# Splitting the per-state dBx product of the Mamba scan into two column halves on the vector engine, with a semaphore for each half

A Trainium2 kernel in raw Bass, reviewed for correctness before it was run.

## The reference

~~~python
import numpy as np
import jax
import jax.numpy as jnp
def _softmax(x, axis=-1):
    return jax.nn.softmax(x, axis=axis)
def _gelu(x):
    return jax.nn.gelu(x, approximate=True)
def _silu(x):
    return jax.nn.silu(x)
def _sigmoid(x):
    return jax.nn.sigmoid(x)
def _layernorm(x, axis=-1, eps=1e-05):
    m = jnp.mean(x, axis=axis, keepdims=True)
    v = jnp.var(x, axis=axis, keepdims=True)
    return (x - m) / jnp.sqrt(v + eps)
def _scatter_add(tgt, idx, src, axis=0):
    return tgt.at[idx].add(src)
def _segment_sum(src, seg, n):
    return jax.ops.segment_sum(src, seg, n)
kernel_name = 'mk_sandwich_d1_jaxref_r4_8b419f'
def setup_inputs(seed: int=0):
    np.random.seed(seed)
    _w = jnp.asarray
    def _L0_attn_setup():
        import jax, jax.numpy as jnp
        import numpy as np
        D_MODEL = 256
        D_STATE = 16
        D_CONV = 4
        EXPAND = 2
        D_INNER = EXPAND * D_MODEL
        DT_RANK = (D_MODEL + 15) // 16
        BATCH, SEQ_LEN = (2, 512)
        LN_EPS = 1e-05
        def _silu(v):
            return v * jax.nn.sigmoid(v)
        def _selective_scan(x, delta, A, B, C, Dp):
            b, L, d_inner = x.shape
            d_state = A.shape[1]
            xT = jnp.swapaxes(x, 0, 1)
            dT = jnp.swapaxes(delta, 0, 1)
            BT = jnp.swapaxes(B, 0, 1)
            CT = jnp.swapaxes(C, 0, 1)
            def step(h, inp):
                x_t, d_t, B_t, C_t = inp
                dA = jnp.exp(d_t[:, :, None] * A[None, :, :])
                h = dA * h + (d_t * x_t)[:, :, None] * B_t[:, None, :]
                y_t = jnp.einsum('bds,bs->bd', h, C_t)
                return (h, y_t)
            h0 = jnp.zeros((b, d_inner, d_state), x.dtype)
            _, yT = jax.lax.scan(step, h0, (xT, dT, BT, CT))
            y = jnp.swapaxes(yT, 0, 1)
            return y + x * Dp[None, None, :]
        if __name__ == '__main__':
            out = reference(**setup_inputs())
            print(out.shape, out.dtype)
        key = jax.random.key(seed)
        ks = jax.random.split(key, 10)
        s = lambda n: 1.0 / np.sqrt(n)
        x = jax.random.normal(ks[0], (BATCH, SEQ_LEN, D_MODEL), dtype=jnp.float32)
        norm_g = jnp.ones((D_MODEL,), jnp.float32)
        norm_b = jnp.zeros((D_MODEL,), jnp.float32)
        in_proj_w = jax.random.normal(ks[1], (2 * D_INNER, D_MODEL), jnp.float32) * s(D_MODEL)
        conv_w = jax.random.normal(ks[2], (D_INNER, D_CONV), jnp.float32) * s(D_CONV)
        conv_b = jax.random.normal(ks[3], (D_INNER,), jnp.float32) * 0.02
        x_proj_w = jax.random.normal(ks[4], (DT_RANK + 2 * D_STATE, D_INNER), jnp.float32) * s(D_INNER)
        dt_proj_w = jax.random.normal(ks[5], (D_INNER, DT_RANK), jnp.float32) * s(DT_RANK)
        dt_proj_b = jax.random.normal(ks[6], (D_INNER,), jnp.float32) * 0.02
        log_A = jnp.broadcast_to(jnp.log(jnp.arange(1, D_STATE + 1, dtype=jnp.float32))[None, :], (D_INNER, D_STATE))
        Dp = jnp.ones((D_INNER,), jnp.float32)
        out_proj_w = jax.random.normal(ks[7], (D_MODEL, D_INNER), jnp.float32) * s(D_INNER)
        return {'x': x, 'norm_g': norm_g, 'norm_b': norm_b, 'in_proj_w': in_proj_w, 'conv_w': conv_w, 'conv_b': conv_b, 'x_proj_w': x_proj_w, 'dt_proj_w': dt_proj_w, 'dt_proj_b': dt_proj_b, 'log_A': log_A, 'Dp': Dp, 'out_proj_w': out_proj_w}
    _L0_attn_in = _L0_attn_setup()
    def _L0_ffn_setup():
        import jax, jax.numpy as jnp
        import numpy as np
        D_MODEL = 256
        NHEAD = 16
        HEAD_DIM = D_MODEL // NHEAD
        FF = 512
        NUM_EXPERTS = 8
        EPS = 1e-05
        def _ln(x, g, b):
            m = x.mean(-1, keepdims=True)
            v = ((x - m) ** 2).mean(-1, keepdims=True)
            return (x - m) / jnp.sqrt(v + EPS) * g + b
        def _attention(src, Wq, bq, Wk, bk, Wv, bv, Wo, bo):
            B, T, d = src.shape
            scale = HEAD_DIM ** (-0.5)
            q = (src @ Wq + bq).reshape(B, T, NHEAD, HEAD_DIM)
            k = (src @ Wk + bk).reshape(B, T, NHEAD, HEAD_DIM)
            v = (src @ Wv + bv).reshape(B, T, NHEAD, HEAD_DIM)
            scores = jnp.einsum('bqhd,bkhd->bhqk', q, k) * scale
            probs = jax.nn.softmax(scores, axis=-1)
            out = jnp.einsum('bhqk,bkhd->bqhd', probs, v).reshape(B, T, d)
            return out @ Wo + bo
        def _moe(x, gW, gb, W1, b1, W2, b2):
            B, T, d = x.shape
            xf = x.reshape(-1, d)
            gates = jax.nn.softmax(xf @ gW + gb, axis=-1)
            top2_scores, top2_idx = jax.lax.top_k(gates, 2)
            w = (jax.nn.one_hot(top2_idx, NUM_EXPERTS, dtype=xf.dtype) * top2_scores[..., None]).sum(1)
            h = jax.nn.relu(jnp.einsum('nd,edf->enf', xf, W1) + b1[:, None, :])
            y = jnp.einsum('enf,efd->end', h, W2) + b2[:, None, :]
            out = jnp.einsum('ne,end->nd', w, y)
            return out.reshape(B, T, d)
        key = jax.random.key(seed)
        ks = jax.random.split(key, 12)
        s = 0.02
        d, f, E = (D_MODEL, FF, NUM_EXPERTS)
        return {'src': jax.random.normal(ks[0], (8, 128, d), dtype=jnp.float32), 'Wq': jax.random.normal(ks[1], (d, d), dtype=jnp.float32) * s, 'bq': jnp.zeros((d,), jnp.float32), 'Wk': jax.random.normal(ks[2], (d, d), dtype=jnp.float32) * s, 'bk': jnp.zeros((d,), jnp.float32), 'Wv': jax.random.normal(ks[3], (d, d), dtype=jnp.float32) * s, 'bv': jnp.zeros((d,), jnp.float32), 'Wo': jax.random.normal(ks[4], (d, d), dtype=jnp.float32) * s, 'bo': jnp.zeros((d,), jnp.float32), 'gW': jax.random.normal(ks[5], (d, E), dtype=jnp.float32) * s, 'gb': jnp.zeros((E,), jnp.float32), 'W1': jax.random.normal(ks[6], (E, d, f), dtype=jnp.float32) * s, 'b1': jnp.zeros((E, f), jnp.float32), 'W2': jax.random.normal(ks[7], (E, f, d), dtype=jnp.float32) * s, 'b2': jnp.zeros((E, d), jnp.float32), 'ln1_g': jnp.ones((d,), jnp.float32), 'ln1_b': jnp.zeros((d,), jnp.float32), 'ln2_g': jnp.ones((d,), jnp.float32), 'ln2_b': jnp.zeros((d,), jnp.float32)}
    _L0_ffn_in = _L0_ffn_setup()
    _d = {'L0_attn_x': _L0_attn_in['x'], 'L0_attn_norm_g': _L0_attn_in['norm_g'], 'L0_attn_norm_b': _L0_attn_in['norm_b'], 'L0_attn_in_proj_w': _L0_attn_in['in_proj_w'], 'L0_attn_conv_w': _L0_attn_in['conv_w'], 'L0_attn_conv_b': _L0_attn_in['conv_b'], 'L0_attn_x_proj_w': _L0_attn_in['x_proj_w'], 'L0_attn_dt_proj_w': _L0_attn_in['dt_proj_w'], 'L0_attn_dt_proj_b': _L0_attn_in['dt_proj_b'], 'L0_attn_log_A': _L0_attn_in['log_A'], 'L0_attn_Dp': _L0_attn_in['Dp'], 'L0_attn_out_proj_w': _L0_attn_in['out_proj_w'], 'L0_ffn_Wq': _L0_ffn_in['Wq'], 'L0_ffn_bq': _L0_ffn_in['bq'], 'L0_ffn_Wk': _L0_ffn_in['Wk'], 'L0_ffn_bk': _L0_ffn_in['bk'], 'L0_ffn_Wv': _L0_ffn_in['Wv'], 'L0_ffn_bv': _L0_ffn_in['bv'], 'L0_ffn_Wo': _L0_ffn_in['Wo'], 'L0_ffn_bo': _L0_ffn_in['bo'], 'L0_ffn_gW': _L0_ffn_in['gW'], 'L0_ffn_gb': _L0_ffn_in['gb'], 'L0_ffn_W1': _L0_ffn_in['W1'], 'L0_ffn_b1': _L0_ffn_in['b1'], 'L0_ffn_W2': _L0_ffn_in['W2'], 'L0_ffn_b2': _L0_ffn_in['b2'], 'L0_ffn_ln1_g': _L0_ffn_in['ln1_g'], 'L0_ffn_ln1_b': _L0_ffn_in['ln1_b'], 'L0_ffn_ln2_g': _L0_ffn_in['ln2_g'], 'L0_ffn_ln2_b': _L0_ffn_in['ln2_b']}
    _x0 = _d['L0_attn_x']
    _d['L0_attn_x'] = jax.random.normal(jax.random.fold_in(jax.random.key(seed), 1), (1, 4096, 256), dtype=_x0.dtype)
    del _x0
    return _d
def reference(L0_attn_x, L0_attn_norm_g, L0_attn_norm_b, L0_attn_in_proj_w, L0_attn_conv_w, L0_attn_conv_b, L0_attn_x_proj_w, L0_attn_dt_proj_w, L0_attn_dt_proj_b, L0_attn_log_A, L0_attn_Dp, L0_attn_out_proj_w, L0_ffn_Wq, L0_ffn_bq, L0_ffn_Wk, L0_ffn_bk, L0_ffn_Wv, L0_ffn_bv, L0_ffn_Wo, L0_ffn_bo, L0_ffn_gW, L0_ffn_gb, L0_ffn_W1, L0_ffn_b1, L0_ffn_W2, L0_ffn_b2, L0_ffn_ln1_g, L0_ffn_ln1_b, L0_ffn_ln2_g, L0_ffn_ln2_b):
    def _L0_attn_ref(x, norm_g, norm_b, in_proj_w, conv_w, conv_b, x_proj_w, dt_proj_w, dt_proj_b, log_A, Dp, out_proj_w):
        import jax, jax.numpy as jnp
        import numpy as np
        D_MODEL = 256
        D_STATE = 16
        D_CONV = 4
        EXPAND = 2
        D_INNER = EXPAND * D_MODEL
        DT_RANK = (D_MODEL + 15) // 16
        BATCH, SEQ_LEN = (2, 512)
        LN_EPS = 1e-05
        def _silu(v):
            return v * jax.nn.sigmoid(v)
        def _selective_scan(x, delta, A, B, C, Dp):
            b, L, d_inner = x.shape
            d_state = A.shape[1]
            xT = jnp.swapaxes(x, 0, 1)
            dT = jnp.swapaxes(delta, 0, 1)
            BT = jnp.swapaxes(B, 0, 1)
            CT = jnp.swapaxes(C, 0, 1)
            def step(h, inp):
                x_t, d_t, B_t, C_t = inp
                dA = jnp.exp(d_t[:, :, None] * A[None, :, :])
                h = dA * h + (d_t * x_t)[:, :, None] * B_t[:, None, :]
                y_t = jnp.einsum('bds,bs->bd', h, C_t)
                return (h, y_t)
            h0 = jnp.zeros((b, d_inner, d_state), x.dtype)
            _, yT = jax.lax.scan(step, h0, (xT, dT, BT, CT))
            y = jnp.swapaxes(yT, 0, 1)
            return y + x * Dp[None, None, :]
        if __name__ == '__main__':
            out = reference(**setup_inputs())
            print(out.shape, out.dtype)
        residual = x
        mu = jnp.mean(x, axis=-1, keepdims=True)
        var = jnp.mean((x - mu) ** 2, axis=-1, keepdims=True)
        xn = (x - mu) * jax.lax.rsqrt(var + LN_EPS) * norm_g + norm_b
        xz = jnp.einsum('bld,ed->ble', xn, in_proj_w)
        x_ssm, z = jnp.split(xz, 2, axis=-1)
        L = x.shape[1]
        xpad = jnp.pad(x_ssm, ((0, 0), (D_CONV - 1, 0), (0, 0)))
        conv = sum((xpad[:, k:k + L, :] * conv_w[None, None, :, k] for k in range(D_CONV))) + conv_b
        x_ssm = _silu(conv)
        xp = jnp.einsum('bld,ed->ble', x_ssm, x_proj_w)
        dt, B, C = jnp.split(xp, [DT_RANK, DT_RANK + D_STATE], axis=-1)
        delta = jax.nn.softplus(jnp.einsum('blr,dr->bld', dt, dt_proj_w) + dt_proj_b)
        A = -jnp.exp(log_A)
        y = _selective_scan(x_ssm, delta, A, B, C, Dp)
        y = y * _silu(z)
        out = jnp.einsum('ble,de->bld', y, out_proj_w)
        return out + residual
    def _L0_ffn_ref(src, Wq, bq, Wk, bk, Wv, bv, Wo, bo, gW, gb, W1, b1, W2, b2, ln1_g, ln1_b, ln2_g, ln2_b):
        import jax, jax.numpy as jnp
        import numpy as np
        D_MODEL = 256
        NHEAD = 16
        HEAD_DIM = D_MODEL // NHEAD
        FF = 512
        NUM_EXPERTS = 8
        EPS = 1e-05
        def _ln(x, g, b):
            m = x.mean(-1, keepdims=True)
            v = ((x - m) ** 2).mean(-1, keepdims=True)
            return (x - m) / jnp.sqrt(v + EPS) * g + b
        def _attention(src, Wq, bq, Wk, bk, Wv, bv, Wo, bo):
            B, T, d = src.shape
            scale = HEAD_DIM ** (-0.5)
            q = (src @ Wq + bq).reshape(B, T, NHEAD, HEAD_DIM)
            k = (src @ Wk + bk).reshape(B, T, NHEAD, HEAD_DIM)
            v = (src @ Wv + bv).reshape(B, T, NHEAD, HEAD_DIM)
            scores = jnp.einsum('bqhd,bkhd->bhqk', q, k) * scale
            probs = jax.nn.softmax(scores, axis=-1)
            out = jnp.einsum('bhqk,bkhd->bqhd', probs, v).reshape(B, T, d)
            return out @ Wo + bo
        def _moe(x, gW, gb, W1, b1, W2, b2):
            B, T, d = x.shape
            xf = x.reshape(-1, d)
            gates = jax.nn.softmax(xf @ gW + gb, axis=-1)
            top2_scores, top2_idx = jax.lax.top_k(gates, 2)
            w = (jax.nn.one_hot(top2_idx, NUM_EXPERTS, dtype=xf.dtype) * top2_scores[..., None]).sum(1)
            h = jax.nn.relu(jnp.einsum('nd,edf->enf', xf, W1) + b1[:, None, :])
            y = jnp.einsum('enf,efd->end', h, W2) + b2[:, None, :]
            out = jnp.einsum('ne,end->nd', w, y)
            return out.reshape(B, T, d)
        attn_out = _attention(src, Wq, bq, Wk, bk, Wv, bv, Wo, bo)
        x = _ln(src + attn_out, ln1_g, ln1_b)
        ff = _moe(x, gW, gb, W1, b1, W2, b2)
        return _ln(x + ff, ln2_g, ln2_b)
    x = L0_attn_x
    x = x + _layernorm(_L0_attn_ref(_layernorm(x, axis=-1), L0_attn_norm_g, L0_attn_norm_b, L0_attn_in_proj_w, L0_attn_conv_w, L0_attn_conv_b, L0_attn_x_proj_w, L0_attn_dt_proj_w, L0_attn_dt_proj_b, L0_attn_log_A, L0_attn_Dp, L0_attn_out_proj_w), axis=-1)
    x = x + _layernorm(_L0_ffn_ref(_layernorm(x, axis=-1), L0_ffn_Wq, L0_ffn_bq, L0_ffn_Wk, L0_ffn_bk, L0_ffn_Wv, L0_ffn_bv, L0_ffn_Wo, L0_ffn_bo, L0_ffn_gW, L0_ffn_gb, L0_ffn_W1, L0_ffn_b1, L0_ffn_W2, L0_ffn_b2, L0_ffn_ln1_g, L0_ffn_ln1_b, L0_ffn_ln2_g, L0_ffn_ln2_b), axis=-1)
    return x
_drawn_inputs = setup_inputs
def setup_inputs(seed=0):
    import zlib
    import numpy as np
    out = dict(_drawn_inputs(seed))
    spreads = {'L0_attn_norm_g': (1.0, 0.2),
     'L0_attn_norm_b': (0.0, 0.1),
     'L0_attn_Dp': (1.0, 0.2),
     'L0_ffn_bq': (0.0, 0.8),
     'L0_ffn_bk': (0.0, 0.8),
     'L0_ffn_bv': (0.0, 0.795),
     'L0_ffn_bo': (0.0, 0.1),
     'L0_ffn_gb': (0.0, 0.8),
     'L0_ffn_b1': (0.0, 0.8),
     'L0_ffn_b2': (0.0, 0.8),
     'L0_ffn_ln1_g': (1.0, 0.2),
     'L0_ffn_ln1_b': (0.0, 0.1),
     'L0_ffn_ln2_g': (1.0, 0.2),
     'L0_ffn_ln2_b': (0.0, 0.1)}
    factors = {'L0_attn_conv_b': 6.753,
     'L0_attn_dt_proj_b': 8.0,
     'L0_ffn_Wq': 8.0,
     'L0_ffn_Wk': 8.0,
     'L0_ffn_Wv': 8.0,
     'L0_ffn_Wo': 5.354,
     'L0_ffn_gW': 5.108,
     'L0_ffn_W1': 7.495,
     'L0_ffn_W2': 6.008}
    for name, (base, spread) in spreads.items():
        noise = np.random.default_rng([zlib.crc32(name.encode()), seed]).standard_normal(out[name].shape)
        drawn = base * np.exp(spread * noise) if base else spread * noise
        out[name] = jnp.asarray(drawn.astype(out[name].dtype))
    for name, factor in factors.items():
        out[name] = (out[name] * factor).astype(out[name].dtype)
    return out
~~~

## The kernel before

This version passed the check below.

Parts that the change does not touch are left out, as marked.

~~~python
from contextlib import ExitStack
import numpy as np
import concourse.bass as bass
from concourse import mybir
F32 = mybir.dt.float32
BF16 = mybir.dt.bfloat16
ALU = mybir.AluOpType
ACT = mybir.ActivationFunctionType
X = mybir.AxisListType.X
P = 128
T = 4096
D = 256
KT = D // P
CH = 512
NCH = T // CH
TT = CH // P
DI = 512
CT = DI // P
NS = 16
R = 16
TAPS = 4
XP = R + 2 * NS
H = 16
HD = D // H
NE = 8
FF = 512
FT = FF // P
EPS = 1e-5
TERMS = 6
KR = TERMS * HD
SPLITS = 3
VW = 32
NB = H * NCH
NT = T // P
UNITS = NT // 2
# ... lines 36 to 39 left out
class Scratch:
    def __init__(self, nc):
        self.x1 = nc.dram_tensor("x1_scratch", (T, D), F32).ap()
        self.src = nc.dram_tensor("src_scratch", (T, D), F32).ap()
        self.v = nc.dram_tensor("v_scratch", (T, D), F32).ap()
        self.q = nc.dram_tensor("q_scratch", (SPLITS, D, T), BF16).ap()
        self.k = nc.dram_tensor("k_scratch", (SPLITS, D, T), BF16).ap()
        self.attn = nc.dram_tensor("attn_scratch", (T, D), F32).ap()
def settled(engine, sem, value):
    engine.wait_ge(sem, value)
def inverse_deviations(nc, pool, sems, n, mv, powers, met):
    _, var_ready, rstd_ready, rstd, eps_added = sems
    settled(pool, *met)
    pool.wait_ge(var_ready, n)
    nc.gpsimd.tensor_tensor(rstd[:, :], mv[:, :, 1], powers[:, 0, :], ALU.add).then_inc(eps_added, 1)
    settled(pool, *met)
    pool.wait_ge(eps_added, n)
    nc.gpsimd.tensor_tensor(rstd[:, :], rstd[:, :], powers[:, 1, :], ALU.pow).then_inc(rstd_ready, 1)
def layernorm(nc, dve, src, dst, stats, mv, sems, n, done, value):
    stats_done, var_ready, rstd_ready, rstd, _ = sems
    for t in range(TT):
        last = nc.vector.bn_stats(stats[:, t, :], src(t))
    last.then_inc(stats_done, 1)
    dve.wait_ge(stats_done, n)
    nc.vector.memset(rstd[:, 0:1], 0.0)
    for t in range(TT):
        last = nc.vector.bn_aggr(mv[:, t, :], stats[:, t, :])
    last.then_inc(var_ready, 1)
    dve.wait_ge(rstd_ready, n)
    for t in range(TT):
        last = nc.vector.tensor_scalar(dst(t), src(t), mv[:, t, 0:1], rstd[:, t:t + 1], ALU.subtract, ALU.mult)
    last.then_inc(done, 1)
    dve.wait_ge(done, value)
def token_rows(dram, chunk):
    rows = dram[chunk * CH:(chunk + 1) * CH, :] if type(chunk) is int else dram[bass.ds(chunk * CH, CH), :]
    return rows.rearrange("(t p) d -> p t d", p=P)
def mamba_stage(nc, a, scr):
    ctx, stage = ExitStack(), "mamba"
    with ctx:
        def sb(name, shape, dt=F32):
            return ctx.enter_context(nc.sbuf_tensor(f"{stage}_{name}", shape, dt))
        def sem(name):
            return ctx.enter_context(nc.semaphore(f"{stage}_{name}"))
        ident = sb("ident", [P, P])
        w_in = sb("w_in", [P, KT, 2 * DI])
        w_xp = sb("w_xp", [P, CT, XP])
        w_dt = sb("w_dt", [R, DI])
        w_out = sb("w_out", [P, CT, D])
        w_qkv = sb("w_qkv", [P, KT, 3, D])
        conv_w = sb("conv_w", [P, CT, TAPS])
        conv_b = sb("conv_b", [P, CT])
        dt_b = sb("dt_b", [P, CT])
        d_skip = sb("d_skip", [P, CT])
        a_neg = sb("a_neg", [P, CT, NS])
        norm_g = sb("norm_g", [P, KT])
        norm_b = sb("norm_b", [P, KT])
        qk_b = sb("qk_b", [P, 4])
        bv_rows = sb("bv_rows", [P, D])
        conv_diag = sb("conv_diag", [P, CT, TAPS, P])
        skip_diag = sb("skip_diag", [P, CT, P])
        select = sb("select", [P, 2 * NS, P], BF16)
        xin = sb("xin", [P, 2, TT, D])
        xn0 = sb("xn0", [P, 2, TT, D])
        xm = sb("xm", [P, TT, D])
        mo = sb("mo", [P, TT, D])
        srcT = sb("srcT", [P, KT, CH])
        xs = sb("xs", [P, CT, TAPS - 1 + CH])
        zs = sb("zs", [P, CT, CH])
        xc = sb("xc", [P, CT, CH])
        xp = sb("xp", [XP, CH])
        xp_parts = sb("xp_parts", [P, SPLITS, CH], BF16)
        soft = sb("soft", [P, CT, CH])
        delta = sb("delta", [P, CT, CH])
        dx = sb("dx", [P, CT, CH])
        dA = sb("dA", [P, 2, CT, CH])
        dBx = sb("dBx", [P, CT, CH])
        hs = sb("hs", [P, 2, CT, CH])
        c_rows = sb("c_rows", [P, 2, CH])
        hc = sb("hc", [P, 2, CT, CH])
        carry = sb("carry", [P, NS, CT])
        x1c = sb("x1c", [P, TT, D])
        srcc = sb("srcc", [P, TT, D])
        vc = sb("vc", [P, TT, D])
        qk_parts = sb("qk_parts", [P, SPLITS, 4, CH], BF16)
        yg = soft
        qk = dBx
        xmT = hc[:, 0, 0:KT, :]
        stats = sb("stats", [P, TT, 6])
        mv = sb("mv", [P, TT, 2])
        rstd = sb("rstd", [P, TT])
        powers = sb("powers", [P, 2, TT])
        table_warm = sb("table_warm", [P, 1])
        bank = ctx.enter_context(nc.psum_tensor("m_bank", [P, 8, CH], F32))
        (weights_in, x_in, consts_zero, consts_set, signs, diags, xm_ready, xmT_ps, xmT_ready, inproj_ps, halo_done,
         xs_ready, zs_ready, conv_ps, xc_ready, xp_ps, xp_ready, parts_ready, dt_ps, abs_done, relu_done, exp_done,
         soft_ready, delta_ready, dx_ready, bc_ps, dA_ready, c_ready, dBx_ready, scan_done, carry_done,
         hc_ready, y_added, yg_ready, mo_ps, src_ready, srcT_ps, srcT_ready, qk_ps, qk_biased, qk_hi,
         qk_rest, qk_mid, qk_parts_ready, v_ps, v_ready, stored, xn0_ready, mo_ready,
         mo_normal, x1_ready, stats_done, var_ready, rstd_ready, eps_added) = [sem(n) for n in (
             "weights_in x_in consts_zero consts_set signs diags xm_ready xmT_ps xmT_ready inproj_ps halo_done "
             "xs_ready zs_ready conv_ps xc_ready xp_ps xp_ready parts_ready dt_ps abs_done relu_done exp_done "
             "soft_ready delta_ready dx_ready bc_ps dA_ready c_ready dBx_ready scan_done carry_done "
             "hc_ready y_added yg_ready mo_ps src_ready srcT_ps srcT_ready qk_ps qk_biased qk_hi "
             "qk_rest qk_mid qk_parts_ready v_ps v_ready stored xn0_ready mo_ready "
             "mo_normal x1_ready stats_done var_ready rstd_ready eps_added").split()]
        IN_BANKS = 2, 3, 6, 7, 4, 5, 0, 1
        PARTS = slice(0, CT // 2), slice(CT // 2, CT)
        STORES = 3 + 2 * SPLITS * 2
        ln_sems = stats_done, var_ready, rstd_ready, rstd, eps_added
        block = ctx.enter_context(nc.Block())
        loads = [
            (w_in[:, :, :], a["in_w"].rearrange("(k p) n -> p k n", p=P)),
            (w_xp[:, :, :], a["xp_w"].rearrange("(k p) n -> p k n", p=P)),
            (w_dt[:, :], a["dt_w"]),
            (w_out[:, :, :], a["out_w"].rearrange("(k p) n -> p k n", p=P)),
            (w_qkv[:, :, 0, :], a["Wq"].rearrange("(k p) n -> p k n", p=P)),
            (w_qkv[:, :, 1, :], a["Wk"].rearrange("(k p) n -> p k n", p=P)),
            (w_qkv[:, :, 2, :], a["Wv"].rearrange("(k p) n -> p k n", p=P)),
            (conv_w[:, :, :], a["conv_w"].rearrange("(c p) k -> p c k", p=P)),
            (a_neg[:, :, :], a["log_A"].rearrange("(c p) s -> p c s", p=P)),
            (conv_b[:, :], a["conv_b"]),
            (dt_b[:, :], a["dt_b"]),
            (d_skip[:, :], a["Dp"]),
            (norm_g[:, :], a["norm_g"]),
            (norm_b[:, :], a["norm_b"]),
            (qk_b[:, 0:2], a["bq"]),
            (qk_b[:, 2:4], a["bk"]),
            (bv_rows[:, :], a["bv"].rearrange("(o d) -> o d", o=1).broadcast_to((P, D))),
        ]
        met = weights_in, 16 * len(loads)
        @block.sync
        def _(sp):
            sp.dma_start(xin[:, 0, :, :], token_rows(a["x"], 0)).then_inc(x_in, 16)
            for dst, src in loads:
                sp.dma_start(dst, src).then_inc(weights_in, 16)
            sp.wait_ge(x_in, 16)
            sp.dma_start(xin[:, 1, :, :], token_rows(a["x"], 1)).then_inc(x_in, 16)
            with sp.Fori(0, NCH) as c:
                settled(sp, *met)
                sp.wait_ge(src_ready, c + 1)
                settled(sp, *met)
                sp.wait_ge(x_in, 16 * (c + 2))
                sp.dma_start(xin[:, bass.ds(c % 2, 1), :, :].rearrange("p o t d -> p (o t) d"),
                             token_rows(a["x"], (c + 2) % NCH)).then_inc(x_in, 16)
                sp.dma_start(token_rows(scr.x1, c), x1c[:, :, :]).then_inc(stored, 16)
                sp.dma_start(token_rows(scr.src, c), srcc[:, :, :]).then_inc(stored, 16)
                settled(sp, *met)
                sp.wait_ge(v_ready, c + 2)
                sp.dma_start(token_rows(scr.v, c), vc[:, :, :]).then_inc(stored, 16)
                settled(sp, *met)
                sp.wait_ge(qk_parts_ready, c + 1)
                for n in range(SPLITS):
                    for i, dram in ((0, scr.q), (1, scr.k)):
                        for j in range(2):
                            sp.dma_start(dram[n, j * P:(j + 1) * P, bass.ds(c * CH, CH)],
                                         qk_parts[:, n, 2 * i + j, :]).then_inc(stored, 16)
            sp.wait_ge(x_in, 16 * (NCH + 2))
            sp.wait_ge(stored, 16 * (STORES * NCH + 1))
        @block.gpsimd
        def _(pool):
            nc.gpsimd.memset(ident[:, :], 0.0).then_inc(consts_zero, 1)
            nc.gpsimd.memset(select[:, :, :], 0.0).then_inc(consts_zero, 1)
            nc.gpsimd.memset(xp_parts[:, :, :], 0.0).then_inc(consts_zero, 1)
            pool.wait_ge(consts_zero, 3)
            nc.gpsimd.affine_select(out=ident[:, :], in_=ident[:, :], compare_op=ALU.not_equal, fill=1.0,
                                    base=0, pattern=[[-1, P]], channel_multiplier=1).then_inc(consts_set, 1)
            nc.gpsimd.affine_select(out=select[:, :, :], in_=select[:, :, :], compare_op=ALU.not_equal, fill=1.0,
                                    base=-R, pattern=[[-1, 2 * NS], [0, P]], channel_multiplier=1).then_inc(consts_set, 1)
            nc.gpsimd.memset(carry[:, :, :], 0.0).then_inc(consts_set, 1)
            nc.gpsimd.memset(powers[:, 0, :], EPS).then_inc(consts_set, 1)
            nc.gpsimd.memset(powers[:, 1, :], -0.5).then_inc(consts_set, 1)
            pool.wait_ge(consts_set, 5)
            pool.sem_inc(hc_ready, 2)
            pool.sem_inc(y_added, 2)
            pool.sem_inc(scan_done, 2 * CT)
            pool.sem_inc(dBx_ready, 1)
            pool.sem_inc(c_ready, 1)
            pool.sem_inc(qk_biased, 4)
            pool.sem_inc(v_ready, 1)
            pool.sem_inc(stored, 16)
            for n in range(2):
                inverse_deviations(nc, pool, ln_sems, n + 1, mv, powers, (consts_set, 5))
            with pool.Fori(0, NCH) as c:
                for n in range(2):
                    inverse_deviations(nc, pool, ln_sems, 4 * c + n + 3, mv, powers, met)
                with pool.Fori(0, NS // 2) as s2:
                    for half in range(2):
                        u = c * NS + s2 * 2 + half
                        pool.wait_ge(c_ready, u + 2)
                        pool.wait_ge(scan_done, (u + 3) * CT)
                        pool.wait_ge(y_added, u + 1)
                        nc.gpsimd.tensor_tensor(hc[:, half, :, :], hs[:, half, :, :],
                                                c_rows[:, half:half + 1, :].broadcast_to((P, CT, CH)),
                                                ALU.mult).then_inc(hc_ready, 1)
                for n in range(2, 4):
                    inverse_deviations(nc, pool, ln_sems, 4 * c + n + 3, mv, powers, met)
        @block.vector
        def _(dve):
            dve.wait_ge(consts_set, 5)
            nc.vector.memset(xs[:, :, :], 0.0).then_inc(diags, 1)
            def normal_inputs(c, half, n):
                src = xin[:, half, :, :].rearrange("p o t d -> p (o t) d")
                dst = xn0[:, half, :, :].rearrange("p o t d -> p (o t) d")
                dve.wait_ge(x_in, 16 * (c + 1))
                nc.vector.memset(rstd[:, 0:1], 0.0)
                layernorm(nc, dve, lambda t: src[:, t, :], lambda t: dst[:, t, :], stats, mv, ln_sems, n, xn0_ready, c + 1)
                nc.vector.memset(rstd[:, 0:1], 0.0)
                layernorm(nc, dve, lambda t: dst[:, t, :], lambda t: xm[:, t, :], stats, mv, ln_sems, n + 1, xm_ready, c + 1)
            normal_inputs(0, slice(0, 1), 1)
            dve.wait_ge(weights_in, 16 * len(loads))
            for ct in range(CT):
                for k in range(TAPS):
                    nc.vector.tensor_scalar(conv_diag[:, ct, k, :], ident[:, :], conv_w[:, ct, k:k + 1], None,
                                            ALU.mult).then_inc(diags, 1)
                nc.vector.tensor_scalar(skip_diag[:, ct, :], ident[:, :], d_skip[:, ct:ct + 1], None,
                                        ALU.mult).then_inc(diags, 1)
            dve.wait_ge(signs, 1)
            nc.vector.tensor_scalar(a_neg[:, :, :], a_neg[:, :, :], -1.0, None, ALU.mult).then_inc(diags, 1)
            dve.wait_ge(diags, CT * (TAPS + 1) + 2)
            with dve.Fori(0, NCH) as c:
                dve.wait_ge(xmT_ps, c + 1)
                normal_inputs(c + 1, bass.ds((c + 1) % 2, 1), 4 * c + 3)
                dve.wait_ge(xp_ps, c + 1)
                nc.vector.tensor_copy(xp[:, :], bank[0:XP, 6, :]).then_inc(xp_ready, 1)
                dve.wait_ge(xp_ready, 4 * c + 1)
                nc.vector.tensor_copy(xp_parts[0:XP, 0, :], xp[:, :]).then_inc(xp_ready, 1)
                dve.wait_ge(xp_ready, 4 * c + 2)
                nc.vector.tensor_tensor(qk[0:XP, 0, :], xp[:, :], xp_parts[0:XP, 0, :], ALU.subtract).then_inc(xp_ready, 1)
                dve.wait_ge(xp_ready, 4 * c + 3)
                nc.vector.tensor_copy(xp_parts[0:XP, 1, :], qk[0:XP, 0, :]).then_inc(xp_ready, 1)
                dve.wait_ge(xp_ready, 4 * c + 4)
                nc.vector.tensor_tensor(xp_parts[0:XP, 2, :], qk[0:XP, 0, :], xp_parts[0:XP, 1, :],
                                        ALU.subtract).then_inc(parts_ready, 1)
                for j in range(CT):
                    dve.wait_ge(abs_done, CT * c + j + 1)
                    nc.vector.tensor_scalar(delta[:, j, :], bank[:, j, :], dt_b[:, j:j + 1], 0.0, ALU.add,
                                            ALU.max).then_inc(relu_done, 1)
                dve.wait_ge(relu_done, CT * (c + 1))
                for n, part in enumerate(PARTS):
                    dve.wait_ge(soft_ready, len(PARTS) * c + n + 1)
                    nc.vector.tensor_tensor(delta[:, part, :], delta[:, part, :], soft[:, part, :], ALU.add).then_inc(delta_ready, 1)
                for n, part in enumerate(PARTS):
                    dve.wait_ge(delta_ready, len(PARTS) * c + n + 1)
                    nc.vector.tensor_tensor(dx[:, part, :], delta[:, part, :], xc[:, part, :], ALU.mult).then_inc(dx_ready, 1)
                dve.wait_ge(dx_ready, len(PARTS) * (c + 1))
                nc.vector.memset(rstd[:, 0:1], 0.0)
                with dve.Fori(0, NS // 2) as s2:
                    for half in range(2):
                        u = c * NS + s2 * 2 + half
                        own_carry = bass.ds(s2 * 2 + half, 1)
                        dve.wait_ge(bc_ps, u + 1)
                        nc.vector.tensor_tensor(dBx[:, :, :], dx[:, :, :], bank[:, 4 + half:5 + half, :].broadcast_to((P, CT, CH)),
                                                ALU.mult).then_inc(dBx_ready, 1)
                        dve.wait_ge(dA_ready, (u + 1) * CT)
                        dve.wait_ge(hc_ready, u + 1)
                        dve.wait_ge(dBx_ready, u + 2)
                        for ct in range(CT):
                            nc.vector.tensor_tensor_scan(hs[:, half, ct, :], dA[:, half, ct, :], dBx[:, ct, :],
                                                         carry[:, own_carry, ct], ALU.mult, ALU.add).then_inc(scan_done, 1)
                        dve.wait_ge(scan_done, (u + 3) * CT)
                        nc.vector.tensor_scalar(carry[:, own_carry, :].rearrange("p o c -> p (o c)"),
                                                hs[:, half, :, CH - 1], 1.0, None, ALU.mult).then_inc(carry_done, 1)
                dve.wait_ge(carry_done, NS * (c + 1))
                nc.vector.tensor_copy(xs[:, :, 0:TAPS - 1], xs[:, :, CH:CH + TAPS - 1]).then_inc(halo_done, 1)
                dve.wait_ge(halo_done, c + 1)
                dve.wait_ge(y_added, NS * (c + 1) + 2)
                nc.vector.tensor_tensor(yg[:, :, :], bank[:, 0:CT, :], zs[:, :, :], ALU.mult).then_inc(yg_ready, 1)
                dve.wait_ge(mo_ps, c + 1)
                tokens_ps = bank[:, 4:6, :].rearrange("p b (h d) -> p (b h) d", d=D)
                nc.vector.tensor_tensor(mo[:, :, :], tokens_ps, xn0[:, bass.ds(c % 2, 1), :, :].rearrange("p o t d -> p (o t) d"),
                                        ALU.add).then_inc(mo_ready, 1)
                dve.wait_ge(mo_ready, c + 1)
                layernorm(nc, dve, lambda t: mo[:, t, :], lambda t: mo[:, t, :], stats, mv, ln_sems, 4 * c + 5, mo_normal, c + 1)
                dve.wait_ge(stored, 16 * (STORES * c + 1))
                nc.vector.tensor_tensor(x1c[:, :, :], mo[:, :, :], xin[:, bass.ds(c % 2, 1), :, :].rearrange("p o t d -> p (o t) d"),
                                        ALU.add).then_inc(x1_ready, 1)
                dve.wait_ge(x1_ready, c + 1)
                layernorm(nc, dve, lambda t: x1c[:, t, :], lambda t: srcc[:, t, :], stats, mv, ln_sems, 4 * c + 6, src_ready, c + 1)
                dve.wait_ge(qk_hi, c + 1)
                nc.vector.tensor_tensor(qk[:, :, :], qk[:, :, :], qk_parts[:, 0, :, :], ALU.subtract).then_inc(qk_rest, 1)
                dve.wait_ge(v_ps, c + 1)
                nc.vector.tensor_tensor(vc[:, :, :], tokens_ps, bv_rows[:, :].rearrange("p (o d) -> p o d", o=1)
                                        .broadcast_to((P, TT, D)), ALU.add).then_inc(v_ready, 1)
                dve.wait_ge(qk_mid, c + 1)
                nc.vector.tensor_tensor(qk_parts[:, 2, :, :], qk[:, :, :], qk_parts[:, 1, :, :],
                                        ALU.subtract).then_inc(qk_parts_ready, 1)
                dve.wait_ge(qk_parts_ready, c + 1)
        @block.scalar
        def _(act):
            act.wait_ge(weights_in, 16 * len(loads))
            nc.scalar.activation(a_neg[:, :, :], a_neg[:, :, :], ACT.Exp).then_inc(signs, 1)
            act.wait_ge(diags, 1)
            def in_projected(c):
                act.wait_ge(xmT_ps, c + 1)
                for k in range(KT):
                    nc.scalar.activation(xmT[:, k, :], bank[:, k, :], ACT.Identity, bias=norm_b[:, k:k + 1],
                                         scale=norm_g[:, k:k + 1]).then_inc(xmT_ready, 1)
                for j in range(CT):
                    act.wait_ge(inproj_ps, 2 * CT * c + j + 1)
                    nc.scalar.activation(xs[:, j, TAPS - 1:], bank[:, IN_BANKS[j], :], ACT.Copy).then_inc(xs_ready, 1)
                for j in range(CT):
                    act.wait_ge(inproj_ps, 2 * CT * c + CT + j + 1)
                    nc.scalar.activation(zs[:, j, :], bank[:, IN_BANKS[CT + j], :], ACT.Silu).then_inc(zs_ready, 1)
            in_projected(0)
            act.wait_ge(diags, CT * (TAPS + 1) + 2)
            with act.Fori(0, NCH) as c:
                for j in range(CT):
                    act.wait_ge(conv_ps, CT * c + j + 1)
                    nc.scalar.activation(xc[:, j, :], bank[:, j, :], ACT.Silu,
                                         bias=conv_b[:, j:j + 1]).then_inc(xc_ready, 1)
                for j in range(CT):
                    act.wait_ge(dt_ps, CT * c + j + 1)
                    nc.scalar.activation(soft[:, j, :], bank[:, j, :], ACT.Abs, bias=dt_b[:, j:j + 1]).then_inc(abs_done, 1)
                act.wait_ge(abs_done, CT * (c + 1))
                nc.scalar.activation(soft[:, :, :], soft[:, :, :], ACT.Exp, scale=-1.0).then_inc(exp_done, 1)
                act.wait_ge(exp_done, 2 * c + 1)
                for part in PARTS:
                    nc.scalar.activation(soft[:, part, :], soft[:, part, :], ACT.Ln, bias=1.0).then_inc(soft_ready, 1)
                nc.scalar.activation(table_warm[:, :], conv_b[:, 0:1], ACT.Exp, scale=0.0).then_inc(exp_done, 1)
                act.wait_ge(delta_ready, len(PARTS) * (c + 1))
                act.wait_ge(exp_done, 2 * c + 2)
                with act.Fori(0, NS // 2) as s2:
                    for half in range(2):
                        u = c * NS + s2 * 2 + half
                        act.wait_ge(scan_done, (u + 1) * CT)
                        for ct in range(CT):
                            nc.scalar.activation(dA[:, half, ct, :], delta[:, ct, :], ACT.Exp,
                                                 scale=a_neg[:, ct, bass.ds(s2 * 2 + half, 1)]).then_inc(dA_ready, 1)
                        act.wait_ge(bc_ps, u + 1)
                        act.wait_ge(hc_ready, u + 1)
                        nc.scalar.activation(c_rows[:, half, :], bank[:, 6 + half, :], ACT.Copy).then_inc(c_ready, 1)
                in_projected(c + 1)
                act.wait_ge(srcT_ps, c + 1)
                nc.scalar.activation(srcT[:, :, :], bank[:, 0:KT, :], ACT.Copy).then_inc(srcT_ready, 1)
                for i, b in enumerate((2, 3, 6, 7)):
                    act.wait_ge(qk_ps, 4 * c + i + 1)
                    nc.scalar.activation(qk[:, i, :], bank[:, b, :], ACT.Identity, bias=qk_b[:, i:i + 1]
                                         ).then_inc(qk_biased, 1)
                act.wait_ge(qk_biased, 4 * (c + 2))
                nc.scalar.activation(qk_parts[:, 0, :, :], qk[:, :, :], ACT.Copy).then_inc(qk_hi, 1)
                act.wait_ge(qk_rest, c + 1)
                nc.scalar.activation(qk_parts[:, 1, :, :], qk[:, :, :], ACT.Copy).then_inc(qk_mid, 1)
        @block.tensor
        def _(pe):
            pe.wait_ge(consts_set, 5)
            def transposed(src, done):
                for k in range(KT):
                    for t in range(TT):
                        last = nc.tensor.transpose(bank[:, k, t * P:(t + 1) * P], src[:, t, k * P:(k + 1) * P],
                                                   ident[:, :])
                last.then_inc(done, 1)
            def in_projection(c, first=False):
                pe.wait_ge(xm_ready, c + 1)
                transposed(xm, xmT_ps)
                pe.wait_ge(c_ready, NS * c + 1)
                pe.wait_ge(xmT_ready, KT * (c + 1))
                for j in range(2 * CT):
# ... lines 397 to 405 left out
            with pe.Fori(0, NCH) as c:
# ... lines 407 to 425 left out
                def state_rows(s, half):
                    for i in range(2):
                        for n in range(SPLITS):
                            last = nc.tensor.matmul(
                                bank[:, 4 + 2 * i + half, :],
                                select[:, bass.ds(i * NS + s, 1), :].rearrange("r o p -> r (o p)"), xp_parts[:, n, :],
                                start=n == 0, stop=n == SPLITS - 1)
                    last.then_inc(bc_ps, 1)
                def add_state(u, half):
                    pe.wait_ge(hc_ready, u + 3)
                    for ct in range(CT):
                        last = nc.tensor.matmul(bank[:, ct, :], ident[:, :], hc[:, half, ct, :],
                                                start=False, stop=True, skip_group_check=True)
                    last.then_inc(y_added, 1)
                for half in range(2):
                    state_rows(half, half)
                pe.wait_ge(relu_done, CT * (c + 1))
                for ct in range(CT):
                    nc.tensor.matmul(bank[:, ct, :], skip_diag[:, ct, :], xc[:, ct, :], start=True, stop=True,
                                     skip_group_check=True)
                with pe.Fori(0, NS // 2 - 1) as s2:
                    for half in range(2):
                        u = c * NS + s2 * 2 + half
                        pe.wait_ge(dBx_ready, u + 2)
                        pe.wait_ge(c_ready, u + 2)
                        state_rows(s2 * 2 + half + 2, half)
                        add_state(u, half)
# ... lines 453 to 455 left out
                for t in range(TT):
                    for ct in range(CT):
                        last = nc.tensor.matmul(bank[:, 4 + t // 2, (t % 2) * D:(t % 2 + 1) * D],
                                                yg[:, ct, t * P:(t + 1) * P], w_out[:, ct, :],
                                                start=ct == 0, stop=ct == CT - 1)
                last.then_inc(mo_ps, 1)
                in_projection(c + 1)
# ... lines 463 to 477 left out
MAX_JOBS = TT * NCH
EARLY = 16
PAIRS = UNITS // 2
RING = 3
SUMS_AT = 2
ROWS_AT = 1
ROWS_JOB = EARLY - 4 - (3 - ROWS_AT)
NP = 4
def attention_stage(nc, a, scr):
    ctx, stage = ExitStack(), "attention"
    with ctx:
        def sb(name, shape, dt=F32):
            return ctx.enter_context(nc.sbuf_tensor(f"{stage}_{name}", shape, dt))
        def sem(name):
            return ctx.enter_context(nc.semaphore(f"{stage}_{name}"))
# ... lines 493 to 507 left out
        bank = ctx.enter_context(nc.psum_tensor(f"{stage}_bank", [P, 8, CH], F32))
        SCORES, MAXES, OUT, SMALL = 0, 3, 6, 7
# ... lines 510 to 513 left out
        HEAD_LOADS = 2 * TERMS
# ... lines 515 to 563 left out
        CONSTS = 3 + P // VW
# ... lines 565 to 586 left out
        def _(dve):
            dve.wait_ge(consts, CONSTS)
            small = bank[:, SMALL, 0:TT * VW].rearrange("p (t w) -> p t w", w=VW)
            def scale_by_sums(b):
# ... lines 591 to 593 left out
                nc.vector.tensor_tensor(attn[:, tiles, head], small[:, :, 0:HD],
                                        sums[:, :].rearrange("p (t o) -> p t o", o=1).broadcast_to((P, TT, HD)),
                                        ALU.mult).then_inc(normal, 1)
            def normalise(b):
                dve.wait_ge(summed, b + 2)
# ... lines 599 to 733 left out
NEXT_AT = 2
def expert_stage(nc, a, scr, out):
    ctx, stage = ExitStack(), "experts"
    with ctx:
        def sb(name, shape, dt=F32):
            return ctx.enter_context(nc.sbuf_tensor(f"{stage}_{name}", shape, dt))
        def sem(name):
            return ctx.enter_context(nc.semaphore(f"{stage}_{name}"))
# ... lines 742 to 774 left out
        bank = ctx.enter_context(nc.psum_tensor(f"{stage}_bank", [P, 8, CH], F32))
# ... lines 776 to 785 left out
        def to_rows(name, width):
            return a[name].rearrange("(o d) -> o d", o=1).broadcast_to((P, width))
        loads = [
            (wo[:, :, :], a["Wo"].rearrange("(k p) n -> p k n", p=P)),
# ... lines 790 to 877 left out
        def _(dve):
            dve.wait_ge(consts, 2)
            dve.wait_ge(*met)
            def over_tiles(v):
                return v[:, :].rearrange("p (o d) -> p o d", o=1).broadcast_to((P, TT, v.shape[-1]))
            def halves(first):
                return bank[:, first:first + 2, :].rearrange("p b (h d) -> p (b h) d", d=D)
            def block_input(c, n):
# ... lines 886 to 891 left out
                layernorm(nc, dve, lambda t: xa[:, t, :], lambda t: xn[:, t, :], stats, mv, ln_sems, n, normal1, c + 1)
                nc.vector.tensor_tensor(xn[:, :, :], xn[:, :, :], over_tiles(rows["ln1_g"]), ALU.mult).then_inc(scaled, 1)
                dve.wait_ge(scaled, c + 1)
                nc.vector.tensor_tensor(xa[:, :, :], xn[:, :, :], over_tiles(rows["ln1_b"]), ALU.add).then_inc(xa_ready, 1)
            def expert_weights(c):
# ... lines 897 to 903 left out
                def per_token(v):
                    return v[:, :].rearrange("p (t o) -> p t o", o=1).broadcast_to((P, TT, NE))
                nc.vector.tensor_tensor(logits[:, :, :], logits[:, :, :], per_token(top), ALU.subtract).then_inc(shifted, 1)
                dve.wait_ge(exp_done, c + 1)
# ... lines 908 to 910 left out
                dve.wait_ge(gate_steps, base + 4)
                nc.vector.tensor_tensor(gates[:, :, :], gates[:, :, :], per_token(top), ALU.mult).then_inc(gate_steps, 1)
                dve.wait_ge(gate_steps, base + 5)
                others = [gates[:, :, :].rearrange("p t (o j) -> p t o j", o=1).broadcast_to((P, TT, NE, NE))[:, t, :, :]
                          for t in range(TT)]
                own = [gates[:, :, :].rearrange("p t (e o) -> p t e o", o=1).broadcast_to((P, TT, NE, NE))[:, t, :, :]
                       for t in range(TT)]
                for t in range(TT):
# ... lines 919 to 922 left out
                for t in range(TT):
                    last = nc.vector.tensor_tensor(ties[:, t, :, :], ties[:, t, :, :], before[:, :, :], ALU.mult)
                last.then_inc(gate_steps, 1)
                dve.wait_ge(gate_steps, base + 7)
# ... lines 927 to 929 left out
                dve.wait_ge(gate_steps, base + 9)
                nc.vector.scalar_tensor_tensor(weights[:, :, :], rank[:, :, :], 1.5, gates[:, :, :], ALU.is_lt, ALU.mult
                                               ).then_inc(weights_ready, 1)
            block_input(0, 1)
            expert_weights(0)
            with dve.Fori(0, NCH) as c:
# ... lines 936 to 938 left out
                for e in range(NE):
                    dve.wait_ge(y_ps, c * NE + e + 1)
                    y = halves(6)
                    for t in range(TT):
                        last = nc.vector.scalar_tensor_tensor(acc[:, t, :], y[:, t, :], weights[:, t, e:e + 1], acc[:, t, :],
                                                              ALU.mult, ALU.add)
                    last.then_inc(y_added, 1)
                    dve.wait_ge(y_added, c * NE + e + 2)
# ... lines 947 to 949 left out
                layernorm(nc, dve, lambda t: acc[:, t, :], lambda t: xn[:, t, :], stats, mv, ln_sems, 3 * c + 3, normal2, 2 * c + 1)
                nc.vector.tensor_tensor(xn[:, :, :], xn[:, :, :], over_tiles(rows["ln2_g"]), ALU.mult).then_inc(added, 1)
                dve.wait_ge(added, 2 * c + 2)
                nc.vector.tensor_tensor(acc[:, :, :], xn[:, :, :], over_tiles(rows["ln2_b"]), ALU.add).then_inc(moe_normal, 1)
# ... lines 954 to 959 left out
        def _(pe):
            pe.wait_ge(consts, 2)
            pe.wait_ge(*met)
            def transposed(src, done):
                for k in range(KT):
                    for t in range(TT):
                        last = nc.tensor.transpose(bank[:, k, t * P:(t + 1) * P], src[:, t, k * P:(k + 1) * P], ident[:, :])
                last.then_inc(done, 1)
            def by_tokens(first, lhsT, rhs, n, done):
                for t in range(TT):
                    for k in range(n):
                        last = nc.tensor.matmul(bank[:, first + t // 2, (t % 2) * D:(t % 2 + 1) * D], lhsT(k, t), rhs(k),
                                                start=k == 0, stop=k == n - 1)
                last.then_inc(done, 1)
            pe.wait_ge(at_loaded, 16)
            transposed(at_in, atT_ps)
# ... lines 976 to 1042 left out
def kernel(**inputs):
# ... lines 1044 to 1047 left out
    for name, value in layouts(inputs).items():
        value = np.ascontiguousarray(value)
        arrays[f"in_{name}"] = value
        args[name] = nc.dram_tensor(f"in_{name}", value.shape, mybir.dt.from_np(value.dtype), kind="ExternalInput").ap()
    out = nc.dram_tensor("out", (T, D), F32, kind="ExternalOutput").ap()
# ... lines 1053 to 1056 left out
~~~

## The change

For each state of the selective scan, the vector engine multiplies dx by the broadcast B row to form dBx, then runs four scans over it. The change issues that product as two operations over `PARTS`, each covering half of the channel tiles. The first half signals a new semaphore, `dBx_begun`, and the second keeps `dBx_ready`. The first two scans then wait only for the first half, so the completion latency of the second half is hidden behind work that does not need it.

~~~diff
--- before.py
+++ after.py
@@ -131,15 +131,15 @@
         table_warm = sb("table_warm", [P, 1])
         bank = ctx.enter_context(nc.psum_tensor("m_bank", [P, 8, CH], F32))
         (weights_in, x_in, consts_zero, consts_set, signs, diags, xm_ready, xmT_ps, xmT_ready, inproj_ps, halo_done,
          xs_ready, zs_ready, conv_ps, xc_ready, xp_ps, xp_ready, parts_ready, dt_ps, abs_done, relu_done, exp_done,
-         soft_ready, delta_ready, dx_ready, bc_ps, dA_ready, c_ready, dBx_ready, scan_done, carry_done,
+         soft_ready, delta_ready, dx_ready, bc_ps, dBx_begun, dA_ready, c_ready, dBx_ready, scan_done, carry_done,
          hc_ready, y_added, yg_ready, mo_ps, src_ready, srcT_ps, srcT_ready, qk_ps, qk_biased, qk_hi,
          qk_rest, qk_mid, qk_parts_ready, v_ps, v_ready, stored, xn0_ready, mo_ready,
          mo_normal, x1_ready, stats_done, var_ready, rstd_ready, eps_added) = [sem(n) for n in (
              "weights_in x_in consts_zero consts_set signs diags xm_ready xmT_ps xmT_ready inproj_ps halo_done "
              "xs_ready zs_ready conv_ps xc_ready xp_ps xp_ready parts_ready dt_ps abs_done relu_done exp_done "
-             "soft_ready delta_ready dx_ready bc_ps dA_ready c_ready dBx_ready scan_done carry_done "
+             "soft_ready delta_ready dx_ready bc_ps dBx_begun dA_ready c_ready dBx_ready scan_done carry_done "
              "hc_ready y_added yg_ready mo_ps src_ready srcT_ps srcT_ready qk_ps qk_biased qk_hi "
              "qk_rest qk_mid qk_parts_ready v_ps v_ready stored xn0_ready mo_ready "
              "mo_normal x1_ready stats_done var_ready rstd_ready eps_added").split()]
         IN_BANKS = 2, 3, 6, 7, 4, 5, 0, 1
@@ -287,14 +287,18 @@
                     for half in range(2):
                         u = c * NS + s2 * 2 + half
                         own_carry = bass.ds(s2 * 2 + half, 1)
                         dve.wait_ge(bc_ps, u + 1)
-                        nc.vector.tensor_tensor(dBx[:, :, :], dx[:, :, :], bank[:, 4 + half:5 + half, :].broadcast_to((P, CT, CH)),
-                                                ALU.mult).then_inc(dBx_ready, 1)
+                        for part, done in zip(PARTS, (dBx_begun, dBx_ready)):
+                            nc.vector.tensor_tensor(dBx[:, part, :], dx[:, part, :],
+                                                    bank[:, 4 + half:5 + half, :].broadcast_to((P, CT // 2, CH)),
+                                                    ALU.mult).then_inc(done, 1)
                         dve.wait_ge(dA_ready, (u + 1) * CT)
                         dve.wait_ge(hc_ready, u + 1)
-                        dve.wait_ge(dBx_ready, u + 2)
+                        dve.wait_ge(dBx_begun, u + 1)
                         for ct in range(CT):
+                            if ct == CT // 2:
+                                dve.wait_ge(dBx_ready, u + 2)
                             nc.vector.tensor_tensor_scan(hs[:, half, ct, :], dA[:, half, ct, :], dBx[:, ct, :],
                                                          carry[:, own_carry, ct], ALU.mult, ALU.add).then_inc(scan_done, 1)
                         dve.wait_ge(scan_done, (u + 3) * CT)
                         nc.vector.tensor_scalar(carry[:, own_carry, :].rearrange("p o c -> p (o c)"),
~~~

## The check

The check is the build for the chip, then a run in the instruction-level simulator with its race detector on. The run must end, and the outputs must be finite and agree with the reference within bounds. The ways it can end:

A. it passes
B. a data race: two accesses to the same memory (SBUF, PSUM or DRAM) that nothing orders, a PSUM bank conflict among them
C. a semaphore race: a wait that different increments can meet, or an increment or clear that is not ordered with a wait and can change what the wait sees
D. deadlock or hang: instructions wait on each other for ever, whether the build finds the cycle, the simulator stops, or the run times out
E. NaN or inf turns up in an output or on the way
F. wrong values: finite, but they differ from the reference by more than the check allows
G. a read of memory that was never written or still holds another tile's data, or an access out of bounds
H. the build refuses the kernel: no space, an operand or instruction that the hardware rules do not allow, or a check of the builder such as low-precision accumulation
I. the chip stops the program with an error

## The review, before the run

**Data into the scans.** The first product writes `dBx[:, 0:2, :]` and increments `dBx_begun`. The scans for ct 0 and 1 follow `dve.wait_ge(dBx_begun, u + 1)`. The second product writes `dBx[:, 2:4, :]` and increments `dBx_ready`. The scans for ct 2 and 3 follow `dve.wait_ge(dBx_ready, u + 2)`, issued at `ct == CT // 2`. With CT = 4 and `PARTS` cut at 2, each scan reads only columns whose product has been waited for. Read-after-write on the same engine is therefore covered by a semaphore, as before.

**Counts.** `dBx_begun` starts at 0 and nothing else increments it. Unit u = c·16 + 2·s2 + half brings it to u + 1, and the wait asks for u + 1. The last unit, u = 127, reaches 128.
`dBx_ready` starts at 1 from `pool.sem_inc(dBx_ready, 1)` and gets one increment per unit, so it reaches u + 2 as before. If both halves had incremented `dBx_ready`, the waits on the tensor engine would have been met early. They do not.

**PSUM banks 4 and 5.** This place carries the most risk. Both halves read `bank[:, 4 + half:5 + half, :]`. The tensor engine rewrites that bank in `state_rows(s2 * 2 + half + 2, half)` after `pe.wait_ge(dBx_ready, u + 2)`. Only the second half raises that semaphore. The vector queue is strict FIFO, so completion of the second half covers the first half's read too. The passing version already relies on this: `layernorm` signals only its `last` operation, and the expert loop reads PSUM in four operations and signals only on the last. Had `dBx_begun` been given to the tensor engine, the bank could be overwritten under the second read. It was not.

**Reuse of dBx between units.** The next unit's first product overwrites columns 0 and 1. Before that, the engine passes `dve.wait_ge(scan_done, (u + 3) * CT)`. With 2·CT seeded, that value needs all four scans of unit u. Both halves are free to be rewritten.

**The alias `qk = dBx`.** The scalar engine writes `qk` after `qk_ps`, which follows srcT and `src_ready`. The vector engine raises `src_ready` only after every scan of the chunk. In the next chunk the products come after the `qk_mid` and `qk_parts_ready` waits at the end of the loop body. Splitting the product changes neither order.

**The `dx`, `hs`, `carry` and `dA` buffers.** `dx` is complete after `dx_ready` and is rewritten only in the next chunk by the same engine. The `dA_ready` and `hc_ready` waits still precede the first scan. The carry copy still waits for all four scans.

**Deadlock.** No wait moved on another engine. Apart from Pool's seed on `dBx_ready`, the two new wait points on the vector engine depend only on its own earlier instructions, which are already in the queue. `bc_ps` still gates both products, and state rows are still produced two units ahead.

**Shapes and hardware rules.** `(P, 1, CH)` is broadcast to `(P, CT // 2, CH)`, which matches `dx[:, part, :]` and `dBx[:, part, :]`. Each product has one PSUM input and one SBUF input, within the rule of at most one tensor input from PSUM per vector instruction that the Trainium skill's PSUM page gives. All operands start at partition 0.

**Names.** `dBx_begun` sits between `bc_ps` and `dA_ready` in both the tuple and the string, so no semaphore is shifted. The stage has 56 semaphores, below the 256 on the core, of which some are reserved. The loop variable `done` shadows nothing that is used later in the function.

**Numerics.** The operation is elementwise, so the values are unchanged. No element is left unwritten.

Least trusted is the reliance on the second half's increment to cover the first half's PSUM read. The expert loop's use of the same pattern closes it. Some tensor-engine lines are not shown, but any wait there on `dBx_ready` keeps its old meaning.

A 95%, B 2%, C 1%, D 0.5%, E 0.2%, F 0.5%, G 0.2%, H 0.5%, I 0.1%

Forecast: A.

## The result

The version passed the check.

## Which parts matter

Each of these was run through the same check:

- the change without its part at lines 141 to 141 (from `"soft_ready delta_ready dx_ready bc_ps dA_ready c_ready dBx_ready scan`) of the kernel before: was refused by the build ("ValueError: not enough values to unpack (expected 56, got 55) /   line 1057, in kernel: program(nc, args, out) /   line 1044, in program: mamba_stage(nc, a, scr)")
- the change without its part at lines 291 to 297 (from `nc.vector.tensor_tensor(dBx[:, :, :], dx[:, :, :], bank[:, 4 + half:5 `) of the kernel before: passed the check

## Why

The change splits one elementwise product into two, moves one wait and adds another. It holds because each semaphore still marks exactly the event that its waiters need.

**Read-after-write on the vector engine.** The first product writes columns 0 and 1 of `dBx` and raises `dBx_begun`. The second writes columns 2 and 3 and raises `dBx_ready`. `dve.wait_ge(dBx_begun, u + 1)` stands before the scans of ct 0 and 1, and `dve.wait_ge(dBx_ready, u + 2)` stands before those of ct 2 and 3. Program order alone is not a safe basis: the Trainium skill's VectorE page reports stale reads on trn2 between two directly consecutive vector instructions with no semaphore between them. One instruction in between removed them there, and here others do lie between, but that is a measurement and not a guarantee. Leaving out the wait at `if ct == CT // 2:` would leave that read with no semaphore to order it (not run).

**The thresholds differ by one for a reason.** `dBx_ready` is seeded by `pool.sem_inc(dBx_ready, 1)`, so after unit u it stands at u + 2. `dBx_begun` has no seed and stands at u + 1. Two slips follow from mixing them up (not run):
- `dve.wait_ge(dBx_begun, u + 2)` would hang at u = 0. The count is 1, and the next increment lies behind the wait in the same queue.
- `dve.wait_ge(dBx_ready, u + 1)` would already be met by the previous unit or, at u = 0, by the seed, so the last two scans would not wait for their product.

**PSUM banks 4 and 5.** Both products read `bank[:, 4 + half:5 + half, :]`. The tensor engine rewrites that bank in `state_rows(s2 * 2 + half + 2, half)` after `pe.wait_ge(dBx_ready, u + 2)`. Of the two products only the later raises `dBx_ready`, and the kernel relies on the in-order vector queue for its completion to stand for both reads. The race detector accepted this.

Two slips would break it (not run). With the pair in `zip(PARTS, (dBx_begun, dBx_ready))` reversed, the tensor engine would be released while the second product could still be reading. With both products raising `dBx_ready`, the count would be 3 after unit 0. After the first product alone it would be 2, already the value the tensor engine waits for at u = 0, so bank 4 would be free to be rewritten while the second product could still be reading it.

**Reuse of `dBx`.** The next unit overwrites columns 0 and 1 first. Before that the vector engine passes `dve.wait_ge(scan_done, (u + 3) * CT)`. The seed is 2·CT = 8 and each unit adds 4, so the value 4(u + 3) needs all four scans of unit u.

The alias `qk = dBx` is also used early in each chunk, where `qk[0:XP, 0, :]` holds the remainder of the xp split. Its last reader is followed in the same queue by the relu, delta and dx steps. `dve.wait_ge(dx_ready, len(PARTS) * (c + 1))` stands before the first product.

**What the runs decide.** Without the added name in the string, the build refuses with "not enough values to unpack (expected 56, got 55)", so the two lists must change together. With the loop-body change left out, the version passes too. The split is therefore not needed for a correct result, and a semaphore that is declared but never used does no harm to the check.

**What stays open.** No timing is shown, so whether the split saves time is not settled. No run tests one of the new waits by itself, so that each is necessary rests on the counting above.

## On a chip

The simulator pass leaves open whether one increment on the second product covers the first product's PSUM read on the chip. The Trainium skill's PSUM page, which describes the vector queue as strict FIFO and engine-attached increments as firing on completion, supports it. No chip run and no timing is shown.

## The review in hindsight

The forecast was right. The deciding step was to ask who else waits on `dBx_ready`, and to see that "Only the second half raises that semaphore", so the tensor engine's release still comes after both reads of the bank. The counts, u + 1 without a seed and u + 2 with one, were worked out, the first of them up to the last unit. The figure of 56 semaphores agrees with the build message of the run that left out the name.

One small gap is real. Under the alias `qk = dBx` the review treats the use at the end of the chunk but not the early use of `qk[0:XP, 0, :]` in the xp split, which lies in a column that the new first product overwrites. The `dx_ready` wait closes it, so the conclusion does not change.

## What to carry to other kernels

When one instruction that signals is split into several, list every waiter of its semaphore on every engine. On a compute engine with an in-order queue, leave that semaphore on the last piece in queue order, and check that a release still means all reads are done. DMAs issued from one engine need not complete in issue order, so this does not carry over to them in general: a later DMA that runs on fewer SDMA engines says nothing about the earlier one's other engines. Give an earlier piece its own semaphore, and work out its threshold from its own seed instead of copying the neighbour's. Where names are unpacked from a string, change both lists: the run with only one of them changed was refused at the build.
